# A change to a kernel

A Trainium2 kernel in raw Bass. Each change is traced through the code before it is run; then its result is given, and at the end why.

## The inputs

From the reference program:

~~~python
kernel_name = 'mk_flamingo_gated_d2_seqx_r8_6de8d7'
~~~

The reference program's inputs, by name, type and shape:

~~~text
x: float32 [16, 128, 256]
ctx_2048: float32 [16, 128, 256]
mask_Bx1x2048_fk1: float32 [16, 1, 256]
g_xattn: float32 [2]
g_ffn: float32 [2]
L0_xattn_time_decay: float32 [256]
L0_xattn_time_first: float32 [256]
L0_ffn_gate_w: float32 [704, 256]
L0_ffn_up_w: float32 [704, 256]
L0_ffn_down_w: float32 [256, 704]
L0_ffn_gate_s: float32 [704]
L0_ffn_up_s: float32 [704]
L0_ffn_down_s: float32 [256]
L1_xattn_Wq: float32 [128, 128]
L1_xattn_bq: float32 [128]
L1_xattn_Wk: float32 [128, 128]
L1_xattn_bk: float32 [128]
L1_xattn_Wv: float32 [128, 128]
L1_xattn_bv: float32 [128]
L1_ffn_Wg: float32 [256, 8]
L1_ffn_W1: float32 [8, 256, 352]
L1_ffn_W3: float32 [8, 256, 352]
L1_ffn_W2: float32 [8, 352, 256]
L1_ffn_sw1: float32 [256, 352]
L1_ffn_sw3: float32 [256, 352]
L1_ffn_sw2: float32 [352, 256]
~~~

## The kernel

This version passes the check below. Parts that the changes do not touch are left out, as marked.

~~~python
from contextlib import ExitStack
import concourse.bass as bass
from concourse import mybir
fp32 = mybir.dt.float32
bf16 = mybir.dt.bfloat16
u32 = mybir.dt.uint32
ALU = mybir.AluOpType
ACT = mybir.ActivationFunctionType
AX = mybir.AxisListType
P = 128
B, C = 16, 256
NG, GB = 4, 4
GT = GB * P
INTER = 704
NI = -(-INTER // P)
HEADS, HD = 16, 8
T = 256
NE, EH = 8, 352
NH = -(-EH // P)
CAP = B * P // NE
SLOTS = NE * CAP
NEG = 1000000.0
EPS = 1e-5
STACK = 60
def width(i, n):
    return min(P, n - i * P)
class Chain:
    def __init__(self, eng, sem, start=0):
        self.eng, self.sem, self.start, self.n = eng, sem, start, 0
    def do(self, ins):
        ins.then_inc(self.sem, 1)
        self.n += 1
        return self.n
    def wait(self, n=None):
        self.eng.wait_ge(self.sem, self.start + (self.n if n is None else n))
def flamingo_kernel(nc, x, ctx, mask, g_xattn, g_ffn, time_decay, time_first, gate_wT, up_wT, down_wT,
                    gate_s, up_s, down_s, wqT, bq, wkT, bk, wvT, bv, Wg, W1, W3, W2, sw1, sw3, sw2, out):
    stack_scr = nc.dram_tensor("stack_scr", [B, 2, STACK * HEADS, T], bf16).ap()
# ... lines 39 to 41 left out
    xt = x.rearrange("b p c -> p b c")
    ct = ctx.rearrange("b p c -> p b c")
    ot = out.rearrange("b p c -> p b c")
    with ExitStack() as keep:
# ... lines 46 to 49 left out
        psum = keep.enter_context(nc.psum_tensor("psum", [P, 8 * 512], fp32))
        bank = [psum[:, i * 512:(i + 1) * 512] for i in range(8)]
        X = sb("X", [P, B, C])
        ident = sb("ident", [P, P])
        tg = sb("tg", [P, 4])
        neghalf = sb("neghalf", [P, GB])
        stats = sb("stats", [P, GB, 6])
        mv = sb("mv", [P, GB, 2])
        veps = sb("veps", [P, GB])
# ... lines 59 to 72 left out
        gw = space_w[:, 0:2 * INTER].rearrange("p (h i) -> p h i", h=2)
        uw = space_w[:, 2 * INTER:4 * INTER].rearrange("p (h i) -> p h i", h=2)
        dw = space_w[:, 4 * INTER:].rearrange("p (i c) -> p i c", c=C)
        Z4 = space_w[:, 0:B * (C + 1)].rearrange("p (b c) -> p b c", c=C + 1)
        Z2 = space_a[:, 0, :].rearrange("p (b c) -> p b c", b=GB)
        ZT, TH, H1 = (space_a[:, i, :].rearrange("p (h t) -> p h t", h=2) for i in (1, 2, 3))
# ... lines 79 to 87 left out
        m_z4T = sem("m_z4T")
        m_zt = sem("m_zt")
        s_late = sem("s_late")
# ... lines 91 to 97 stand in the diff
            alone(ch.eng)
            for i in range(n):
                last = ch.do(ch.eng.bn_aggr(mv[:, i, :], stats[:, i, :]))
            ch.wait()
            return ch.eng.tensor_scalar(veps[:, 0:n], mv[:, 0:n, 1], EPS, None, ALU.add)
        def layer_norm_steps(ch, src, dst, n, s_var, s_rstd, nth):
            layer_norm_stats(ch, src, n).then_inc(s_var, 1)
            ch.eng.wait_ge(s_rstd, nth)
            for i in range(n):
                last = ch.eng.tensor_scalar(dst(i), src(i), mv[:, i, 0:1], rstd[:, i:i + 1],
                                            ALU.subtract, ALU.mult)
                if i < n - 1:
                    ch.do(last)
            return last
        LN_STEPS = lambda n: n + n + n - 1
        def power_step(eng, n, s_var, s_rstd, nth):
            eng.wait_ge(s_var, nth)
            eng.tensor_tensor(rstd[:, 0:n], veps[:, 0:n], neghalf[:, 0:n], ALU.pow).then_inc(s_rstd, 1)
# ... lines 116 to 131 left out
        def pool_power4(pool, g):
            pool.wait_ge(m_var, g + 1)
            pool.tensor_tensor(rstd4[:, GB * g:GB * (g + 1)], veps4[:, GB * g:GB * (g + 1)], neghalf[:, :],
                               ALU.pow).then_inc(m_rstd, 1)
# ... lines 136 to 142 left out
        def dve_turn4(dve, g, h, to):
            dve.wait_ge(m_z4T, 2 * g + h + 1)
            dve.tensor_copy(ZT4[:, h, GT * g:GT * (g + 1)], to).then_inc(m_zt, 1)
        with ExitStack() as part:
# ... lines 147 to 149 left out
            def sbw(name, shape, dt=fp32):
                return sb(name, shape, dt, wkv)
            def semp(name):
                return sem(name, part)
            at_one = []
            def primed(name):
                at_one.append(semp(name))
                return at_one[-1]
            hgs = sbp("hgs", [P, NI])
            hgu = sbp("hgu", [P, NI])
            HP = sbp("HP", [P, 8, GT])
            CV = sbw("CV", [P, GB, C])
            dsb = sbw("dsb", [P, C])
            gs = sbw("gs", [P, NI])
            us = sbw("us", [P, NI])
            gates = sbw("gates", [P, 4])
            td = sbw("td", [P, 2])
            tf = sbw("tf", [P, 2])
            tdx = sbw("tdx", [P, 2])
            decay = sbw("decay", [P, 2])
            upos = sbw("upos", [P, 2])
            uneg = sbw("uneg", [P, 2])
            steps01 = sbw("steps01", [P, GB, P])
            DEC = sbw("DEC", [P, 2, GT])
            mrow = sbw("mrow", [B, T])
            mtmp = sbw("mtmp", [B, 3, T])
# ... lines 176 to 181 stand in the diff
            PB = sbw("PB", [P, 2, GB, P])
            SA = sbw("SA", [P, 2, GT])
            SB = sbw("SB", [P, 2, GT])
            NUM = sbw("NUM", [P, 2, GT])
            DEN = sbw("DEN", [P, 2, GT])
            Y = sbw("Y", [P, 2, GT])
            s_ld = semp("s_ld")
            s_wts = semp("s_wts")
            s_x = semp("s_x")
# ... lines 191 to 194 left out
            s_dv0 = semp("s_dv0")
# ... lines 196 to 198 left out
            s_mp = semp("s_mp")
            s_zero = semp("s_zero")
            s_mst = semp("s_mst")
# ... lines 202 to 207 stand in the diff
            s_exp = semp("s_exp")
            s_pab = semp("s_pab")
            s_scan = semp("s_scan")
# ... lines 211 to 219 left out
            s_gu = semp("s_gu")
            s_th = semp("s_th")
            s_h = primed("s_h")
            s_dn = primed("s_dn")
            s_x2 = primed("s_x2")
            WB = [bank[4], bank[5]]
            DB = [bank[6], bank[7]]
            after_wkv = []
            def pe_wkv_in(pe, g, h):
                n = 2 * g + h
                if h == 0:
                    pe.wait_ge(s_z1, g + 1)
                    pe.wait_ge(s_x1, 2 * g)
                pe.wait_ge(s_exp, 2 * n)
                for b in range(GB):
                    last = pe.transpose(WB[0][:, b * P:(b + 1) * P], Z1[:, b, h * P:(h + 1) * P], ident[:])
                last.then_inc(s_kT, 1)
                if h == 0:
                    pe.wait_ge(s_c, 16 * (g + 1))
                pe.wait_ge(s_pab, 2 * n)
                for b in range(GB):
                    last = pe.transpose(WB[1][:, b * P:(b + 1) * P], CV[:, b, h * P:(h + 1) * P], ident[:])
                last.then_inc(s_vT, 1)
            def act_exps(act, g, h):
                act.wait_ge(s_kT, 2 * g + h + 1)
                act.wait_ge(s_y, 2 * g)
                kT = WB[0][:, :].rearrange("p (b t) -> p b t", b=GB)
                act.activation(EB[:, h, :, 1:P], kT[:, :, 1:P], ACT.Exp, bias=uneg[:, h:h + 1]).then_inc(s_exp, 1)
                act.activation(EA[:, h, :, 1:P], kT[:, :, 0:P - 1], ACT.Exp, bias=upos[:, h:h + 1]).then_inc(s_exp, 1)
            def dve_products(dve, g, h):
                n = 2 * g + h
                vT = WB[1][:, :].rearrange("p (b t) -> p b t", b=GB)
                dve.wait_ge(s_vT, 1 + n + 1)
                dve.wait_ge(s_exp, 2 * n + 2)
                dve.wait_ge(s_y, 2 * g)
                dve.tensor_tensor(PA[:, h, :, 1:P], EA[:, h, :, 1:P], vT[:, :, 0:P - 1], ALU.mult).then_inc(s_pab, 1)
                dve.tensor_tensor(PB[:, h, :, :], EB[:, h, :, :], vT, ALU.mult).then_inc(s_pab, 1)
            def dve_scans(dve, g, h):
                n = 2 * g + h
                flat = lambda t: t[:, h, :, :].rearrange("p b t -> p (b t)")
                dve.tensor_tensor_scan(out=SB[:, h, :], data0=DEC[:, h, :], data1=flat(EA), initial=0.0,
                                       op0=ALU.mult, op1=ALU.add).then_inc(s_scan, 1)
                dve.wait_ge(s_pab, 2 * n + 1)
                dve.tensor_tensor_scan(out=SA[:, h, :], data0=DEC[:, h, :], data1=flat(PA), initial=0.0,
                                       op0=ALU.mult, op1=ALU.add).then_inc(s_scan, 1)
            def pool_sums(pool, g, h):
                n = 2 * g + h
                flat = lambda t: t[:, h, :, :].rearrange("p b t -> p (b t)")
                pool.wait_ge(s_scan, 2 * n + 1)
                pool.tensor_tensor(DEN[:, h, :], SB[:, h, :], flat(EB), ALU.add).then_inc(s_den, 1)
                pool.wait_ge(s_scan, 2 * n + 2)
                pool.tensor_tensor(NUM[:, h, :], SA[:, h, :], flat(PB), ALU.add).then_inc(s_num, 1)
            def dve_recip(dve, g, h):
                dve.wait_ge(s_den, 2 * g + h + 1)
                dve.reciprocal(DEN[:, h, :], DEN[:, h, :]).then_inc(s_rec, 1)
            def pool_quot(pool, g, h):
                n = 2 * g + h
                pool.wait_ge(s_rec, n + 1)
                pool.wait_ge(s_num, n + 1)
                pool.wait_ge(s_yT, 2 * g)
                pool.tensor_tensor(Y[:, h, :], NUM[:, h, :], DEN[:, h, :], ALU.mult).then_inc(s_y, 1)
            def pe_wkv_out(pe, g):
                pe.wait_ge(s_y, 2 * g + 2)
                for k in range(2):
                    for b in range(2):
                        for h in range(2):
                            i = 2 * k + b
                            last = pe.transpose(WB[k][:, b * C + h * P:b * C + (h + 1) * P],
                                                Y[:, h, i * P:(i + 1) * P], ident[:])
                    last.then_inc(s_yT, 1)
            def dve_x1(dve, g):
                for k in range(2):
                    dve.wait_ge(s_yT, 2 * g + k + 1)
# ... lines 293 to 310 stand in the diff
                pe.wait_ge(s_h, 1 + NI * g)
                for h in range(2):
                    for b in range(GB):
                        last = pe.transpose(bank[h][:, b * P:(b + 1) * P], Z2[:, b, h * P:(h + 1) * P], ident[:])
                    last.then_inc(s_z2T, 1)
            def act_zt(act, g):
# ... lines 317 to 390 stand in the diff
                    with nc.allow_non_contiguous_dma(reason="small vectors"):
                        load_x(0)
                        sp.dma_start(mrow[:], mask).then_inc(s_mask, 16)
                        load_ctx(0)
                        for dst, src in small:
                            sp.dma_start(dst, src).then_inc(s_ld, 16)
                    sp.dma_start(gw[:, :, :], gate_wT.rearrange("(h p) i -> p h i", p=P)).then_inc(s_wts, 16)
# ... lines 398 to 404 stand in the diff
                                     (wsh1[:, :, :], sw1.rearrange("(h p) e -> p h e", p=P)),
                                     (wsh3[:, :, :], sw3.rearrange("(h p) e -> p h e", p=P)),
# ... lines 407 to 415 stand in the diff
                        return stack_scr[:, side, (48 + lo) * HEADS:(48 + hi) * HEADS, :]
                    def same(row, n):
                        return row.unsqueeze(1).broadcast_to([B, n * HEADS, T])
# ... lines 419 to 421 left out
                    rows = [(mask_rows(0, 0, 3), same(mparts[:, 0, 0, :], 3)), (mask_rows(0, 3, 5), same(mparts[:, 0, 1, :], 2)),
# ... lines 423 to 429 left out
                    for dst, src in rows:
                        sp.dma_start(dst, src).then_inc(s_mst, 16)
# ... lines 432 to 435 left out
                    for a in range(N_ZERO):
                        sp.dma_start(cz[a], zeros[:, 0:2 * C]).then_inc(s_zero, 16)
                    sp.wait_ge(s_mst, 16 * N_ROWS)
                    sp.wait_ge(s_zero, 2 * 16 * N_ZERO)
                @block.scalar
                def _(act):
                    act.wait_ge(s_ld, 16 * N_SMALL)
                    act.activation(tg[:], gates[:], ACT.Tanh).then_inc(s_act0, 1)
                    act.activation(tdx[:], td[:], ACT.Exp).then_inc(s_act0, 1)
                    act.wait_ge(s_act0, 2)
                    act.activation(decay[:], tdx[:], ACT.Exp, scale=-1.0).then_inc(s_act0, 1)
                    act.wait_ge(s_dv0, 2)
# ... lines 448 to 460 stand in the diff
                    pool.memset(neghalf[:], -0.5).then_inc(s_pool0, 1)
                    pool.memset(ident[:], 0.0).then_inc(s_pool0, 1)
# ... lines 463 to 468 left out
                    pool.memset(onesb[:], 1.0).then_inc(s_pool0, 1)
                    pool.memset(wgt[:, :, :], 0.0).then_inc(s_pool0, 1)
# ... lines 471 to 489 stand in the diff
                    pe.wait_ge(s_mask, 16)
                    for h in range(2):
                        last = pe.transpose(bank[7][:, h * B:(h + 1) * B], mrow[:, h * P:(h + 1) * P], ident[0:B, 0:B])
                    last.then_inc(s_mT, 1)
# ... lines 494 to 516 stand in the diff
                    def mask_part(r):
                        ch.wait()
# ... lines 519 to 524 left out
                        ch.do(dve.tensor_tensor(mtmp[:, :, :], mtmp[:, :, :], mparts[:, :, r, :], ALU.subtract))
                    mask_part(0)
# ... lines 527 to 538 stand in the diff
                        ch.do(dve.tensor_scalar(DEC[:, h, :], steps01[:, :, :].rearrange("p b t -> p (b t)"),
                                                decay[:, h:h + 1], None, ALU.mult))
                    ch.wait()
                    for h in range(2):
                        dve_products(dve, 0, h)
                        dve_scans(dve, 0, h)
# ... lines 545 to 578 stand in the diff
                def sbp(name, shape, dt=fp32):
                    return sb(name, shape, dt, att)
                def semp(name):
                    return sem(name, att)
                NS = GB
                HALF = HEADS // 2
                QKA = sbp("QKA", [P, NS, 2, HALF, T], bf16)
                VP = sbp("VP", [P, NS, 2, HEADS, 32])
# ... lines 587 to 590 left out
                PARTS = sbp("PARTS", [P, 6, T], bf16)
                VF = sbp("VF", [P, 2, P])
# ... lines 593 to 597 left out
                YA = sbp("YA", [P, 2, P])
# ... lines 599 to 653 left out
                def rows_of(h):
                    lo = 64 * (h // HALF)
# ... lines 656 to 658 left out
                def score(pe, k, n, tt, SBK):
                    rows, h = rows_of(head_of(n))
                    return pe.matmul(SBK[n % 2][:, tt * T:(tt + 1) * T], QKA[rows, k, 0, h, tt * P:(tt + 1) * P],
                                     QKA[rows, k, 1, h, :], start=True, stop=True)
                def score_T(pe, k, i, st, j):
                    rows, h = rows_of(4 * j + i)
# ... lines 665 to 733 left out
                def dve_stats(dve, ch, b, step):
# ... lines 735 to 740 left out
                    else:
                        ch.wait()
                        dve.tensor_scalar(veps[:, 0:1], mv[:, 0:1, 1], EPS, None, ALU.add).then_inc(a_var, 1)
                LN_COUNT = lambda b: 1 if isinstance(b, int) and b < GB else b - 2
                def dve_z3(dve, b):
# ... lines 746 to 749 left out
                    dve.tensor_scalar(Z3[:], xb(b), mv[:, n, 0:1], rstd[:, n:n + 1], ALU.subtract, ALU.mult).then_inc(a_z3, 1)
                def dve_vf(dve, b):
# ... lines 752 to 754 left out
                    dve.tensor_tensor(VF[:, :, :], MISC[:, 0:T].rearrange("p (s c) -> p s c", s=2),
                                      bvb[:, :].unsqueeze(1).broadcast_to([P, 2, P]), ALU.add).then_inc(a_vf, 1)
                def dve_reduce(dve, g, k, n, SBK=SBK):
# ... lines 758 to 761 left out
                    dve.tensor_reduce(MX[:, par, head_of(n), :], SBK[n % 2][:, :].rearrange("p (a s) -> p a s", a=2),
                                      axis=AX.X, op=ALU.max).then_inc(a_red, 1)
# ... lines 764 to 776 left out
                def dve_y(dve, ch, b):
                    ch.wait()
                    for tt in range(2):
                        dst = YA[:, tt, :].rearrange("p (j i d) -> p j i d", j=4, i=4)
                        src = yt[:, tt, 0, :].rearrange("p (j r) -> p j r", j=4)[:, :, 0:27]\
# ... lines 782 to 784 left out
                    dst = YA[:, :, :].rearrange("p t (j i d) -> p t j i d", j=4, i=4)[:, :, :, 3, :]
                    src = yt[:, :, 1, :].rearrange("p t (j r) -> p t j r", j=4)[:, :, :, 0:8]
                    dve.tensor_tensor(dst, src, RD[:, :, :, 3].unsqueeze(3).broadcast_to([P, 2, 4, 8]), ALU.mult)\
                        .then_inc(a_ya, 1)
                def dve_x3(dve, b):
                    dve.wait_ge(a_yo, b + 1)
                    dve.tensor_tensor(xb(b), xb(b), MISC[:, 0:T], ALU.add).then_inc(a_x3, 1)
# ... lines 792 to 794 left out
                def act_qk(act, b):
# ... lines 796 to 798 left out
                    for c in range(2):
                        act.activation(QK[:, c * T:(c + 1) * T], MISC[:, c * T:(c + 1) * T], ACT.Identity,
                                       bias=bqk[:, c:c + 1]).then_inc(a_qk, 1)
# ... lines 802 to 809 left out
                def act_nm(act, b):
# ... lines 811 to 813 left out
                    act.activation(NM[:], MISC[0:2 * HEADS, 0:P], ACT.Copy, scale=-1.0).then_inc(a_nm, 1)
# ... lines 815 to 824 left out
                def pool_masked(pool, g, k):
                    pool.wait_ge(a_qk, 2 * (GB * g + k) + 2)
                    pool.wait_ge(a_cx[k], 32 * (g + 1))
                    pool.tensor_tensor(QK2, QK2, MB[:, k, :].unsqueeze(1).broadcast_to([P, 2, T]), ALU.mult).then_inc(a_masked, 1)
                def pool_rest(pool, b, r):
                    pool.wait_ge(a_part, 2 * b + r + 1)
                    pool.tensor_tensor(QK2 if r == 0 else part_of(2), QK2, part_of(r), ALU.subtract).then_inc(a_rest, 1)
                def pool_vp(pool, g, k):
# ... lines 833 to 836 left out
                    for st in range(2):
                        for i in range(4):
                            lo = 9 * i if i < 3 else 0
                            dst = VP[:, k, st, :, :].rearrange("p (j i) c -> p j i c", i=4)[:, :, i, lo:lo + 8]
                            src = VF[:, st, :].rearrange("p (j i d) -> p j i d", j=4, i=4)[:, :, i, :]
# ... lines 842 to 860 left out
                def sp_ctx(sp, g, k):
                    sp.dma_start(CX[:, k, :], ctx[bass.ds(GB * g + k, 1), :, :].rearrange("b p c -> (b p) c")).then_inc(a_cx[k], 16)
                    sp.dma_start(MB[:, k, :], mask[bass.ds(GB * g + k, 1), :].broadcast_to([P, T])).then_inc(a_cx[k], 16)
                def sp_store(sp, g, k):
# ... lines 865 to 867 left out
                    to = stack_scr[bass.ds(b, 1), :, 0:6 * P, :].rearrange("o q (r c) t -> (o c) q r t", c=P)
                    for side, block, parts in ((0, 0, (0, 3)), (1, 0, (3, 6)), (0, 3, (0, 2)), (1, 3, (4, 6)),
                                               (0, 5, (0, 1)), (1, 5, (5, 6))):
                        lo, hi = parts
                        dst, src = to[:, side, block:block + hi - lo, :], PARTS[:, lo:hi, :]
                        sp.dma_start(dst, src).then_inc(a_scr, 16)
# ... lines 874 to 889 left out
                def sp_max_fill(sp, g, k):
                    sp.wait_ge(a_mscr, 16 * (GB * g + k + 1))
                    alone(sp)
                    for half in range(2):
                        lo = 64 * half + STACK - 3
# ... lines 895 to 901 left out
                def turns(eng, slot, ch, sem_, per_batch):
# ... lines 903 to 906 left out
                    group = lambda g: Chain(eng, sem_, after + per_batch * GB * (g - 1)) if ch else None
# ... lines 908 to 919 left out
                DB = [bank[2], bank[3]]
                G3 = NG - 1
                LN4, TURN4 = 3, 9
                with nc.Block() as block:
                    @block.sync
                    def _(sp):
# ... lines 926 to 953 left out
                        with sp.Fori(0, NG - 2) as g:
                            for k in range(3, 3 + GB):
                                sp_batch(*at(g, 0, k))
                        for b in range(GB * (NG - 2) + 3, B):
# ... lines 958 to 964 stand in the diff
                            act_tanh(act, G3, i)
                            if i == 0:
                                act_part(act, 0, 1)
                            elif i > 1:
# ... lines 969 to 975 left out
                        act.wait_ge(s_dn, 1 + 2 * NG)
# ... lines 977 to 1026 left out
                    def _(pe):
# ... lines 1028 to 1036 left out
                        def pair():
# ... lines 1038 to 1040 left out
                                pe.wait_ge(a_vf, AHEAD_V)
                                pe_mxT(pe, 0, 0)
                            if (b, p) == (1, 3):
# ... lines 1044 to 1050 stand in the diff
                                project(0)
                            if i == 5:
                                pair()
                            pe_gu(pe, G3, i, (1,))
                            if i == 5:
                                pair()
                            if i % 2 == 1:
# ... lines 1058 to 1065 stand in the diff
                        pe.wait_ge(a_red, 2 * HEADS)
                        def slot(_, g, k, p):
                            b = GB * g + k
# ... lines 1069 to 1073 left out
                            elif there(b):
# ... lines 1075 to 1112 left out
                    def _(dve):
# ... lines 1114 to 1124 left out
                        for i in range(NI):
                            if i == NI - 1:
                                reduces(0, 0, 4)
                            dve_h1(dve, fch, G3, i)
                            dve_h(dve, fch, G3, i)
                            if i % 2 == 1:
                                dve_vf(dve, i // 2)
# ... lines 1132 to 1140 stand in the diff
                            b = GB * g + k
                            if p == 0 and there(b, AHEAD_Q):
                                dve_stats(dve, ch, b + AHEAD_Q, 0)
# ... lines 1144 to 1170 left out
        with ExitStack() as part:
            def sbp(name, shape, dt=fp32):
                return sb(name, shape, dt, part)
            def semp(name):
                return sem(name, part)
            at_one = []
            def primed(name):
                at_one.append(semp(name))
# ... lines 1179 to 1203 left out
            TH = sbp("THs", [P, NH, GT])
            H1 = sbp("H1s", [P, NH, GT])
# ... lines 1206 to 1243 left out
            m_gath = [semp(f"m_gath{g}") for g in range(NG)]
# ... lines 1245 to 1247 left out
            with nc.Block() as block:
                @block.sync
                def _(sp):
# ... lines 1251 to 1290 left out
                    for g in range(NG):
                        sp.wait_ge(m_out, GB * g + GB)
                        sp.dma_start(ot[:, GB * g:GB * (g + 1), :], X[:, GB * g:GB * (g + 1), :]).then_inc(m_stored, 16)
                    sp.wait_ge(m_stored, 16 * NG)
                @block.gpsimd
                def _(pool):
# ... lines 1297 to 1302 left out
                    pool.iota(tok[:], pattern=[[P, B]], base=SLOTS, channel_multiplier=1).then_inc(m_pool, 1)
# ... lines 1304 to 1324 left out
                def _(act):
                    def tanh_shared(g, i, first=False):
# ... lines 1327 to 1330 left out
                        act.activation(TH[0:m, i, :], bank[2 * i][0:m, :], ACT.Tanh, scale=0.5).then_inc(m_th, 1)
# ... lines 1332 to 1374 left out
                def _(pe):
# ... lines 1376 to 1465 left out
                    def step(e2, s, last=False):
                        e = 2 * e2 + s
                        ahead = (e2 + (s + 1) // 2, (s + 1) % 2)
# ... lines 1469 to 1480 left out
                def _(dve):
# ... lines 1482 to 1556 left out
                    before = ch.n
# ... lines 1558 to 1588 left out
def kernel(**inputs):
# ... lines 1590 to 1610 left out
    for name, v in laid.items():
        arrays[f"in_{name}"] = _np.ascontiguousarray(v)
        args.append(nc.dram_tensor(f"in_{name}", v.shape, _mybir.dt.from_np(v.dtype), kind="ExternalInput").ap())
    args.append(nc.dram_tensor("out_x", (B, P, C), fp32, kind="ExternalOutput").ap())
# ... lines 1615 to 1617 left out
~~~

## The check

Each version is built for the chip and then run in the instruction-level simulator with its race detector on. The run must end, and the outputs must be finite and agree with the reference within bounds. A version can fail by a data race, a semaphore race, a deadlock, NaN or inf, wrong values, a read of memory that it has not written, or a refusal by the build. The simulator fills memory that was never written with NaN and refuses most reads of bytes that still belong to an earlier tile.

## Change 1, to the kernel above

~~~diff
--- before.py
+++ after.py
@@ -91,7 +91,7 @@
         s_alone = {e: sem(f"s_alone_{e}") for e in ("sp", "dve", "pe", "pool")}
         def alone(eng):
             eng.sem_inc(s_alone[{nc.sync: "sp", nc.vector: "dve", nc.tensor: "pe", nc.gpsimd: "pool"}[eng]], 1)
-        def layer_norm_stats(ch, src, n):
+        def layer_norm_stats(ch, src, n, stats=stats, mv=mv, veps=veps):
             for i in range(n):
                 last = ch.do(ch.eng.bn_stats(stats[:, i, :], src(i)))
             ch.wait(last)
@@ -176,6 +176,12 @@
             mparts = sbw("mparts", [B, 3, 3, T], bf16)
             onesb = sbw("onesb", [B, T], bf16)
             Z1 = sbw("Z1", [P, GB, C])
+            stats1 = sbw("stats1", [P, GB, 6])
+            mv1 = sbw("mv1", [P, GB, 2])
+            veps1 = sbw("veps1", [P, GB])
+            negm1 = sbw("negm1", [P, GB])
+            rstd1 = sbw("rstd1", [P, GB])
+            shift1 = sbw("shift1", [P, GB])
             EA = sbw("EA", [P, 2, GB, P])
             EB = sbw("EB", [P, 2, GB, P])
             PA = sbw("PA", [P, 2, GB, P])
@@ -202,6 +208,11 @@
             s_dvech = semp("s_dvech")
             s_var1 = semp("s_var1")
             s_rstd1 = semp("s_rstd1")
+            s_shift1 = semp("s_shift1")
+            s_gate = semp("s_gate")
+            s_xr = semp("s_xr")
+            s_var2 = semp("s_var2")
+            s_rstd2 = semp("s_rstd2")
             s_z1 = semp("s_z1")
             s_kT = semp("s_kT")
             s_vT = primed("s_vT")
@@ -293,18 +304,41 @@
                     xs = X[:, bass.ds(GB * g + 2 * k, 2), :].rearrange("p b c -> p (b c)")
                     dve.scalar_tensor_tensor(out=xs, in0=WB[k][:, :], scalar=tg[:, 0:1], in1=xs,
                                              op0=ALU.mult, op1=ALU.add).then_inc(s_x1, 1)
-            CH1 = 2 * LN_STEPS(GB) + NI
+            CH1 = 2 * GB + LN_STEPS(GB) + NI
+            CH1_LAST = LN_STEPS(GB) + NI
             xt_tile = lambda g: (lambda i: X[:, bass.ds(GB * g + i, 1), :].rearrange("p b c -> p (b c)"))
-            def dve_ln1(dve, ch, g):
-                dve.wait_ge(s_x, 16 * (g + 1))
-                dve.wait_ge(s_kT, 2 * g)
-                layer_norm_steps(ch, xt_tile(g), lambda i: Z1[:, i, :], GB, s_var1, s_rstd1, 2 * g + 1)\
-                    .then_inc(s_z1, 1)
+            def dve_stats1(dve, ch, g):
+                if isinstance(g, int) and g == 0:
+                    dve.wait_ge(s_x, 16)
+                else:
+                    dve.wait_ge(s_xr, 16 * (NG - 1))
+                last = layer_norm_stats(ch, xt_tile(g), GB, stats1, mv1, veps1)
+                last.then_inc(s_var1, 1)
+                dve.tensor_scalar(negm1[:, :], mv1[:, :, 0], -1.0, None, ALU.mult).then_inc(s_var1, 1)
+            def dve_z1(dve, g):
+                dve.wait_ge(s_rstd1, g + 1)
+                for i in range(GB):
+                    last = dve.tensor_scalar(Z1[:, i, :], xt_tile(g)(i), mv1[:, i, 0:1], rstd1[:, i:i + 1],
+                                             ALU.subtract, ALU.mult)
+                last.then_inc(s_z1, 1)
+            def pool_rstd1(pool, g):
+                pool.wait_ge(s_var1, 2 * g + 2)
+                pool.tensor_tensor(rstd1[:, :], veps1[:, :], neghalf[:, 0:GB], ALU.pow).then_inc(s_rstd1, 1)
+            def pool_shift1(pool, g):
+                pool.wait_ge(s_rstd1, g + 1)
+                pool.tensor_tensor(shift1[:, :], negm1[:, :], rstd1[:, :], ALU.mult).then_inc(s_shift1, 1)
+            def act_z1(act, g):
+                act.wait_ge(s_shift1, g)
+                act.wait_ge(s_kT, 2 * g)
+                for i in range(GB):
+                    last = act.activation(Z1[:, i, :], xt_tile(g)(i), ACT.Identity, bias=shift1[:, i:i + 1],
+                                          scale=rstd1[:, i:i + 1])
+                last.then_inc(s_z1, 1)
             def dve_ln2(dve, ch, g):
                 dve.wait_ge(s_x1, 2 * g + 2)
                 dve.wait_ge(s_z2T, 2 * g)
                 alone(dve)
-                layer_norm_steps(ch, xt_tile(g), lambda i: Z2[:, i, :], GB, s_var1, s_rstd1, 2 * g + 2)\
+                layer_norm_steps(ch, xt_tile(g), lambda i: Z2[:, i, :], GB, s_var2, s_rstd2, g + 1)\
                     .then_inc(s_z2, 1)
             def pe_z2T(pe, g):
                 pe.wait_ge(s_z2, g + 1)
@@ -317,74 +351,84 @@
                 for h in range(2):
                     act.wait_ge(s_z2T, 2 * g + h + 1)
                     act.activation(ZT[:, h, :], bank[h][:, :], ACT.Copy).then_inc(s_zt, 1)
+            HALF_I = INTER - (NI - 1) * P
+            HALF_T = GT // 2
             def pe_gu(pe, g, i, sides=(0, 1)):
-                m = width(i, INTER)
                 for side in sides:
                     if i == 0 and side == 0:
                         pe.wait_ge(s_zt, 2 * g + 2)
                     if i >= 2 and side == 0:
                         pe.wait_ge(s_h, 1 + NI * g + i - 1)
+                    to, w = bank[2 * (i % 2) + side], (gw, uw)[side]
                     for h in range(2):
-                        last = pe.matmul(bank[2 * (i % 2) + side][0:m, :], (gw, uw)[side][:, h, i * P:i * P + m],
-                                         ZT[:, h, :], start=(h == 0), stop=(h == 1))
-                    if side == 1:
-                        last.then_inc(s_gu, 1)
+                        if i < NI - 1:
+                            last = pe.matmul(to[:, :], w[:, h, i * P:(i + 1) * P], ZT[:, h, :], start=(h == 0), stop=(h == 1))
+                            continue
+                        for f in range(2):
+                            last = pe.matmul(to[HALF_I * f:HALF_I * (f + 1), 0:HALF_T], w[:, h, i * P:INTER],
+                                             ZT[:, h, HALF_T * f:HALF_T * (f + 1)], start=(h == 0), stop=(h == 1))
+                    last.then_inc((s_gate, s_gu)[side], 1)
+            def columns(i):
+                return slice(0, HALF_T if i == NI - 1 else GT)
             def act_tanh(act, g, i):
-                m = width(i, INTER)
-                act.wait_ge(s_gu, NI * g + i + 1)
-                act.activation(TH[0:m, i % 2, :], bank[2 * (i % 2)][0:m, :], ACT.Tanh,
-                               scale=hgs[0:m, i:i + 1]).then_inc(s_th, 1)
+                n = columns(i)
+                act.wait_ge(s_gate, NI * g + i + 1)
+                act.activation(TH[:, i % 2, n], bank[2 * (i % 2)][:, n], ACT.Tanh, scale=hgs[:, i:i + 1]).then_inc(s_th, 1)
             def dve_h1(dve, ch, g, i):
-                m = width(i, INTER)
+                n = columns(i)
                 dve.wait_ge(s_th, NI * g + i + 1)
-                ch.do(dve.scalar_tensor_tensor(out=H1[0:m, i % 2, :], in0=TH[0:m, i % 2, :], scalar=1.0,
-                                               in1=bank[2 * (i % 2)][0:m, :], op0=ALU.add, op1=ALU.mult))
+                ch.do(dve.scalar_tensor_tensor(out=H1[:, i % 2, n], in0=TH[:, i % 2, n], scalar=1.0,
+                                               in1=bank[2 * (i % 2)][:, n], op0=ALU.add, op1=ALU.mult))
             def dve_h(dve, ch, g, i):
-                m = width(i, INTER)
+                n = columns(i)
                 if i == 0:
                     dve.wait_ge(s_dn, 1 + 2 * g)
+                dve.wait_ge(s_gu, NI * g + i + 1)
                 ch.wait()
-                dve.scalar_tensor_tensor(out=HP[0:m, i, :], in0=H1[0:m, i % 2, :], scalar=hgu[0:m, i:i + 1],
-                                         in1=bank[2 * (i % 2) + 1][0:m, :], op0=ALU.mult,
+                dve.scalar_tensor_tensor(out=HP[:, i, n], in0=H1[:, i % 2, n], scalar=hgu[:, i:i + 1],
+                                         in1=bank[2 * (i % 2) + 1][:, n], op0=ALU.mult,
                                          op1=ALU.mult).then_inc(s_h, 1)
-            def pe_down(pe, g, t, DB, between=None):
+            def pe_down(pe, g, j, DB, between=None):
                 ahead = 0 if between else 1
-                if t == 0:
+                if j == 0:
                     pe.wait_ge(s_x2, 1 + 2 * g)
-                for i in range(NI):
-                    if t == 0 and i in (0, NI - 1):
-                        pe.wait_ge(s_h, 1 + NI * g + (NI - ahead if i == 0 else NI))
-                    m = width(i, INTER)
-                    last = pe.matmul(DB[t // 2][:, (t % 2) * C:(t % 2 + 1) * C], HP[0:m, i, t * P:(t + 1) * P],
-                                     dw[0:m, i, :], start=(i == 0), stop=(i == NI - 1))
-                    if between and i % 2 == 0:
-                        between()
-                if t % 2 == 1:
-                    last.then_inc(s_dn, 1)
+                    pe.wait_ge(s_h, 1 + NI * g + NI - ahead)
+                to = [DB[f][:, j * C:(j + 1) * C] for f in range(2)]
+                for f in range(2):
+                    t = 2 * f + j
+                    for i in range(NI - 1):
+                        pe.matmul(to[f], HP[:, i, t * P:(t + 1) * P], dw[:, i, :], start=(i == 0), stop=False)
+                        if between and i % 2 == 0:
+                            between()
+                if j == 0:
+                    pe.wait_ge(s_h, 1 + NI * g + NI)
+                for f in range(2):
+                    rows = slice(HALF_I * f, HALF_I * (f + 1))
+                    last = pe.matmul(to[f], HP[rows, NI - 1, j * P:(j + 1) * P], dw[rows, NI - 1, :], start=False, stop=True)
+                    if j == 1:
+                        last.then_inc(s_dn, 1)
             def dve_x2(dve, g, DB, ks=(0, 1)):
                 for k in ks:
                     dve.wait_ge(s_dn, 1 + 2 * g + k + 1)
                     xs = X[:, bass.ds(GB * g + 2 * k, 2), :].rearrange("p b c -> p (b c)")
                     dve.scalar_tensor_tensor(out=xs, in0=DB[k][:, :], scalar=tg[:, 2:3], in1=xs,
                                              op0=ALU.mult, op1=ALU.add).then_inc(s_x2, 1)
-            N_SMALL, N_ROWS, N_ZERO = 13, 14, SLOTS // P // 2
+            N_SMALL, N_ROWS, N_ZERO = 15, 14, SLOTS // P // 2
             with nc.Block() as block:
                 @block.sync
                 def _(sp):
                     for primed_sem in at_one:
                         sp.sem_inc(primed_sem, 1)
-                    def load_x(g):
-                        sp.dma_start(X[:, bass.ds(GB * g, GB), :], xt[:, bass.ds(GB * g, GB), :]).then_inc(s_x, 16)
+                    def load_x(g, landed=s_x):
+                        sp.dma_start(X[:, bass.ds(GB * g, GB), :], xt[:, bass.ds(GB * g, GB), :]).then_inc(landed, 16)
                     def load_ctx(g):
                         sp.dma_start(CV[:, :, :], ct[:, bass.ds(GB * g, GB), :]).then_inc(s_c, 16)
                     small = [(gates[:, 0:2], g_xattn.partition_broadcast(P)), (gates[:, 2:4], g_ffn.partition_broadcast(P)),
                              (td[:], time_decay), (tf[:], time_first),
                              (gs[:, 0:NI - 1], gate_s[0:(NI - 1) * P].rearrange("(i p) -> p i", p=P)),
                              (us[:, 0:NI - 1], up_s[0:(NI - 1) * P].rearrange("(i p) -> p i", p=P)),
-                             (gs[0:width(NI - 1, INTER), NI - 1:NI],
-                              gate_s[(NI - 1) * P:INTER].rearrange("(p a) -> p a", a=1)),
-                             (us[0:width(NI - 1, INTER), NI - 1:NI],
-                              up_s[(NI - 1) * P:INTER].rearrange("(p a) -> p a", a=1)),
+                             *[(dst[HALF_I * f:HALF_I * (f + 1), NI - 1:NI], src[(NI - 1) * P:INTER].rearrange("(p a) -> p a", a=1))
+                               for dst, src in ((gs, gate_s), (us, up_s)) for f in range(2)],
                              (dsb[:], down_s.partition_broadcast(P)), (bvb[:], bv.partition_broadcast(P)),
                              (bqk[:, 0:1], bq), (bqk[:, 1:2], bk), (wq[:], wqT)]
                     assert len(small) == N_SMALL
@@ -398,7 +442,12 @@
                     sp.dma_start(uw[:, :, :], up_wT.rearrange("(h p) i -> p h i", p=P)).then_inc(s_wts, 16)
                     n5 = (NI - 1) * P
                     sp.dma_start(dw[:, 0:NI - 1, :], down_wT[0:n5, :].rearrange("(i p) c -> p i c", p=P)).then_inc(s_wts, 16)
-                    sp.dma_start(dw[0:INTER - n5, NI - 1, :], down_wT[n5:INTER, :]).then_inc(s_wts, 16)
+                    for f in range(2):
+                        sp.dma_start(dw[HALF_I * f:HALF_I * (f + 1), NI - 1, :], down_wT[n5:INTER, :]).then_inc(s_wts, 16)
+                    sp.wait_ge(s_vT, 1 + 2)
+                    load_ctx(1)
+                    for g in range(1, NG):
+                        load_x(g, s_xr)
                     sp.wait_ge(s_pool0, 10)
                     for dst, src in ((wk[:], wkT), (wv[:], wvT),
                                      (wgt[:, :, 0:NE], Wg.rearrange("(h p) e -> p h e", p=P)),
@@ -407,9 +456,8 @@
                                      (wsh2[:, 0:2, :], sw2[0:2 * P, :].rearrange("(i p) c -> p i c", p=P)),
                                      (wsh2[0:EH - 2 * P, 2, :], sw2[2 * P:EH, :])):
                         sp.dma_start(dst, src).then_inc(s_late, 16)
-                    with sp.Fori(1, NG) as g:
+                    with sp.Fori(2, NG) as g:
                         sp.wait_ge(s_vT, 1 + 2 * g)
-                        load_x(g)
                         load_ctx(g)
                     sp.wait_ge(s_mp, 1)
                     def mask_rows(side, lo, hi):
@@ -448,13 +496,23 @@
                     act.wait_ge(s_pool0, 5)
                     act_exps(act, 0, 0)
                     act_exps(act, 0, 1)
-                    act.wait_ge(s_dv0, 4)
-                    with act.Fori(0, NG - 1) as g:
-                        act_zt(act, g)
+                    act.wait_ge(s_dv0, 3)
+                    act_z1(act, 1)
+                    act_exps(act, 1, 0)
+                    act_zt(act, 0)
+                    def act_group(g, last):
                         for i in range(NI):
                             act_tanh(act, g, i)
-                            if i < 2:
-                                act_exps(act, g + 1, i)
+                            if i == 0:
+                                act_exps(act, g + 1, 1)
+                            if i == 3 and not last:
+                                act_z1(act, g + 2)
+                        if not last:
+                            act_exps(act, g + 2, 0)
+                        act_zt(act, g + 1)
+                    with act.Fori(0, NG - 2) as g:
+                        act_group(g, False)
+                    act_group(NG - 2, True)
                     act.wait_ge(s_late, 16 * 7)
                 @block.gpsimd
                 def _(pool):
@@ -471,19 +529,28 @@
                     pool.wait_ge(s_pool0, 10)
                     pool.affine_select(out=ident[:], in_=ident[:], compare_op=ALU.not_equal, fill=1.0, base=0,
                                        pattern=[[-1, P]], channel_multiplier=1).then_inc(s_id, 1)
-                    power_step(pool, GB, s_var1, s_rstd1, 1)
+                    pool_rstd1(pool, 0)
                     for h in range(2):
                         pool_sums(pool, 0, h)
                     for h in range(2):
                         pool_quot(pool, 0, h)
-                    power_step(pool, GB, s_var1, s_rstd1, 2)
-                    with pool.Fori(0, NG - 1) as g:
-                        power_step(pool, GB, s_var1, s_rstd1, 2 * g + 3)
-                        for h in range(2):
-                            pool_sums(pool, g + 1, h)
-                        for h in range(2):
-                            pool_quot(pool, g + 1, h)
-                        power_step(pool, GB, s_var1, s_rstd1, 2 * g + 4)
+                    pool_rstd1(pool, 1)
+                    pool_shift1(pool, 1)
+                    power_step(pool, GB, s_var2, s_rstd2, 1)
+                    pool_sums(pool, 1, 0)
+                    def pool_group(g, last):
+                        pool_quot(pool, g + 1, 0)
+                        pool_sums(pool, g + 1, 1)
+                        if not last:
+                            pool_rstd1(pool, g + 2)
+                            pool_shift1(pool, g + 2)
+                        pool_quot(pool, g + 1, 1)
+                        power_step(pool, GB, s_var2, s_rstd2, g + 2)
+                        if not last:
+                            pool_sums(pool, g + 2, 0)
+                    with pool.Fori(0, NG - 2) as g:
+                        pool_group(g, False)
+                    pool_group(NG - 2, True)
                 @block.tensor
                 def _(pe):
                     pe.wait_ge(s_id, 1)
@@ -494,23 +561,31 @@
                     for h in range(2):
                         pe_wkv_in(pe, 0, h)
                     pe_wkv_out(pe, 0)
-                    pe.wait_ge(s_wts, 64)
-                    with pe.Fori(0, NG - 1) as g:
-                        pe_z2T(pe, g)
+                    pe.wait_ge(s_wts, 80)
+                    pe_wkv_in(pe, 1, 0)
+                    pe_z2T(pe, 0)
+                    def pe_group(g, last):
                         for i in range(NI):
                             pe_gu(pe, g, i)
-                            if i < 2:
-                                pe_wkv_in(pe, g + 1, i)
-                        pe.wait_ge(s_dv0, 6)
+                            if i == 0:
+                                pe_wkv_in(pe, g + 1, 1)
+                            if i == NI - 2:
+                                pe_wkv_out(pe, g + 1)
+                        pe.wait_ge(s_dv0, 4)
                         pe.wait_ge(s_mT2, 1)
-                        for t in range(GB):
-                            if t == 2:
-                                pe_wkv_out(pe, g + 1)
-                            pe_down(pe, g, t, DB)
+                        pe_down(pe, g, 0, DB)
+                        if not last:
+                            pe_wkv_in(pe, g + 2, 0)
+                        pe_z2T(pe, g + 1)
+                        pe_down(pe, g, 1, DB)
+                    with pe.Fori(0, NG - 2) as g:
+                        pe_group(g, False)
+                    pe_group(NG - 2, True)
                 @block.vector
                 def _(dve):
                     ch = Chain(dve, s_dvech)
-                    dve_ln1(dve, ch, 0)
+                    dve_stats1(dve, ch, 0)
+                    dve_z1(dve, 0)
                     dve.wait_ge(s_mask, 16)
                     for j, (mul, add) in enumerate(((-NEG, 0.0), (NEG, -NEG), (-1.0, 1.0))):
                         ch.do(dve.tensor_scalar(mtmp[:, j, :], mrow[:], mul, add, ALU.mult, ALU.add))
@@ -527,12 +602,9 @@
                     dve.wait_ge(s_ld, 16 * N_SMALL)
                     dve.tensor_scalar(upos[:], tf[:], 0.0, -1.0, ALU.max, ALU.mult).then_inc(s_dv0, 1)
                     dve.tensor_scalar(uneg[:], tf[:], 0.0, None, ALU.min).then_inc(s_dv0, 1)
-                    m = width(NI - 1, INTER)
-                    for lo, hi, q in ((0, NI - 1, P), (NI - 1, NI, m)):
-                        dve.tensor_scalar(hgs[0:q, lo:hi], gs[0:q, lo:hi], 0.5, None, ALU.mult).then_inc(s_dv0, 1)
-                    dve.wait_ge(s_dv0, 4)
-                    for lo, hi, q in ((0, NI - 1, P), (NI - 1, NI, m)):
-                        ch.do(dve.tensor_tensor(hgu[0:q, lo:hi], hgs[0:q, lo:hi], us[0:q, lo:hi], ALU.mult))
+                    dve.tensor_scalar(hgs[:], gs[:], 0.5, None, ALU.mult).then_inc(s_dv0, 1)
+                    dve.wait_ge(s_dv0, 3)
+                    ch.do(dve.tensor_tensor(hgu[:], hgs[:], us[:], ALU.mult))
                     dve.wait_ge(s_act0, 3)
                     dve.wait_ge(s_pool0, 10)
                     for h in range(2):
@@ -545,34 +617,45 @@
                     for h in range(2):
                         dve_recip(dve, 0, h)
                     mask_part(1)
+                    dve_stats1(dve, ch, 1)
                     dve_x1(dve, 0)
                     dve_ln2(dve, ch, 0)
                     mask_part(2)
+                    dve_products(dve, 1, 0)
+                    dve_scans(dve, 1, 0)
                     dve.wait_ge(s_mT, 1)
                     dve.tensor_copy(maskT[:, :, :].rearrange("p h b -> p (h b)"), bank[7][:, 0:2 * B]).then_inc(s_mT2, 1)
-                    dve.wait_ge(s_wts, 64)
-                    dve.tensor_tensor(dw[:, 0:NI - 1, :], dw[:, 0:NI - 1, :],
-                                      dsb[:, :].unsqueeze(1).broadcast_to([P, NI - 1, C]), ALU.mult).then_inc(s_dv0, 1)
-                    dve.tensor_tensor(dw[0:m, NI - 1, :], dw[0:m, NI - 1, :], dsb[0:m, :], ALU.mult).then_inc(s_dv0, 1)
+                    dve.wait_ge(s_wts, 80)
+                    dve.tensor_tensor(dw[:, :, :], dw[:, :, :], dsb[:, :].unsqueeze(1).broadcast_to([P, NI, C]),
+                                      ALU.mult).then_inc(s_dv0, 1)
                     ch.do(dve.tensor_scalar(wq[:], wq[:], HD ** -0.5, None, ALU.mult))
                     ch.do(dve.tensor_scalar(bqk[:, 0:1], bqk[:, 0:1], HD ** -0.5, None, ALU.mult))
                     before = ch.n
-                    with dve.Fori(0, NG - 1) as g:
-                        ch = Chain(dve, s_dvech, before + CH1 * g)
-                        dve_ln1(dve, ch, g + 1)
+                    def dve_group(ch, g, last):
+                        dve_recip(dve, g + 1, 0)
                         for i in range(NI):
                             dve_h1(dve, ch, g, i)
                             dve_h(dve, ch, g, i)
-                            if i < 2:
-                                dve_products(dve, g + 1, i)
-                                dve_scans(dve, g + 1, i)
-                            elif i in (2, NI - 1):
-                                dve_recip(dve, g + 1, i // 3)
-                        dve_x1(dve, g + 1)
+                            if i == 0:
+                                dve_products(dve, g + 1, 1)
+                                dve_scans(dve, g + 1, 1)
+                            if i == 1 and not last:
+                                dve_stats1(dve, ch, g + 2)
+                            if i == 2:
+                                dve_recip(dve, g + 1, 1)
+                            if i == 4:
+                                dve_x1(dve, g + 1)
                         dve_ln2(dve, ch, g + 1)
+                        if not last:
+                            dve_products(dve, g + 2, 0)
+                            dve_scans(dve, g + 2, 0)
                         dve_x2(dve, g, DB)
-                        assert ch.n == CH1
-                    after_wkv.append(before + CH1 * (NG - 1))
+                        assert ch.n == (CH1_LAST if last else CH1)
+                    with dve.Fori(0, NG - 2) as g:
+                        dve_group(Chain(dve, s_dvech, before + CH1 * g), g, False)
+                    before += CH1 * (NG - 2)
+                    dve_group(Chain(dve, s_dvech, before), NG - 2, True)
+                    after_wkv.append(before + CH1_LAST)
                     dve.wait_ge(s_x2, 1 + 2 * (NG - 1))
             wkv.close()
             with ExitStack() as att:
@@ -958,7 +1041,6 @@
                             sp_batch(*divmod(b, GB))
                     @block.scalar
                     def _(act):
-                        act_zt(act, G3)
                         act_qk(act, 0)
                         act_part(act, 0, 0)
                         for i in range(NI):
@@ -1044,7 +1126,6 @@
                                 pe.wait_ge(a_nm, 1)
                                 pe_proj_k(pe, 0, AHEAD_V)
                                 pe_proj_q(pe, 0, AHEAD_V)
-                        pe_z2T(pe, G3)
                         for i in range(NI):
                             pe_gu(pe, G3, i, (0,))
                             if i == 0:
@@ -1058,8 +1139,8 @@
                                 values(i // 2)
                             elif i > 0:
                                 project(i // 2)
-                        for t in range(GB):
-                            pe_down(pe, G3, t, DB, pair)
+                        for j in range(2):
+                            pe_down(pe, G3, j, DB, pair)
                         while pairs:
                             pair()
                         pe.wait_ge(s_x2, 1 + 2 * NG)
@@ -1132,9 +1213,8 @@
                             elif i > 0:
                                 dve_z3(dve, i // 2 + 1)
                         reduces(0, 4, 16)
-                        dve_x2(dve, G3, DB, (0,))
                         reduces(1, 0, 12)
-                        dve_x2(dve, G3, DB, (1,))
+                        dve_x2(dve, G3, DB)
                         reduces(1, 12, 16)
                         dve.wait_ge(a_mg, 1)
                         def slot(ch, g, k, p):
~~~

### Trace

1. The hunks in diff order:
- `layer_norm_stats` takes buffers as arguments.
- New tiles `stats1` to `shift1`; five new semaphores.
- `dve_ln1` becomes `dve_stats1`, `dve_z1`, `pool_rstd1`, `pool_shift1` and `act_z1`; `dve_ln2` moves to `s_var2`/`s_rstd2`.
- `pe_gu`, `act_tanh`, `dve_h1` and `dve_h` fold the last 64-row chunk to 128 partitions by 256 columns; `s_gate` is split from `s_gu`.
- `pe_down` runs by column half `j` over both DB banks.
- Loads: 15 small, 5 weight; X groups 1 to 3 on `s_xr`; ctx(1) early.
- All five engine programs are re-pipelined, with the last trip peeled.
- Attention phase: `act_zt(G3)` and `pe_z2T(G3)` removed, `pe_down` over `j`, one joined `dve_x2`.

2. Stats buffers. `negm1` reads `mv1` after the helper's `ch.wait()`, so the DVE read-after-write is closed. `s_var1` gains 2 per group and pool waits `2 * g + 2`: 2, 4, 6, 8. `s_rstd1` is `g + 1`. `s_shift1` skips group 0, so `act_z1(1)` waits 1, and in trip g the wait g+2 meets the (g+2)th shift.

3. Can `dve_stats1(g+2)` overwrite `veps1` or `negm1` while pool reads group g+1? At i=1 DVE has passed `dve.wait_ge(s_exp, 2 * n + 2)` for (g+1,1). That exp followed `s_kT`, then `s_z1`, then `act_z1(g+1)`, which waited for the shift. Pool's overwrite of `rstd1` comes after `pool_sums(g+1,1)`, which also follows ACT's reads. For group 1, `rstd1` was read by `dve_z1(0)`, and DVE posts `s_var1`=4 later on a strict FIFO queue. All ordered.

4. Z1 and X. `s_z1` is 1 from DVE, then 2, 3, 4 from ACT. The increments have two engines, but ACT's first waits `s_kT` 2, which PE posts only after meeting `s_z1` 1; no ambiguity. The same wait protects Z1 from overwrite. X groups 1 to 3 land on `s_xr`, waited only at its full 48, so a partial DMA count cannot satisfy it. ACT reaches X through `s_shift1` behind that wait. `dve_x1(g)` follows Z1's reader through `s_yT`.

5. Loads. The small list is 2+2+2+4+2+2+1 = 15. `gs[64*f:64*(f+1), 5]` fills all 128 rows, so `hgs[:]` reads written bytes. Weights: gw, uw, dw and two dw tails make 5×16 = 80. `s_dv0` becomes upos, uneg, hgs, dw = 4, and the waits are 2, 3 and 4. `load_ctx(1)` waits `s_vT` 3 (primed 1 plus two), so CV is free; the loop takes 5 and 7.

6. `pe_gu` at i=5: HALF_I = 704−640 = 64, HALF_T = 256. For h=0 two starting matmuls write partitions 0–63 and 64–127 of bank 2 (or 3), then h=1 accumulates. Does one start clear the other's bits? The Trainium skill's PSUM page states the clear is per bank and written quadrant, and groups in different quadrants are independent. Different column tiles may use one bank. Every element read by `[:, 0:256]` is written.

7. `pe_down`: t = 2f+j, and the tail uses `HP[rows, 5, j*P:(j+1)*P]`, token 256f+128j = 128t, matching the fold; `dw` is duplicated on rows 64–127. The tail's row tiles 0–63 and 64–127 go to DB[0] and DB[1], distinct banks, so the row-tile collision does not arise. The j=1 start clears bits in a bank whose j=0 group has finished. `s_dn` gains 2 at j=1, as `dve_x2` (1+2g+k+1) and `dve_h` (1+2g) expect. The early partial read of HP waits 5 chunks, and `s_h` 6 precedes the tail.

8. Gate/up bank reuse: the gate for i≥2 waits `s_h` of i−2, so TH and both banks are free. `dve_h` waits `s_gu` before the up bank. `pe_z2T(g+1)` writes banks 0 and 1 after `s_h` 1+6(g+1). Next `pe_gu` at i=0 waits `s_zt`; ZT's overwrite follows `s_z2T`, posted after PE's own in-order reads.

9. Deadlock, prologue: `dve_stats1(1)` needs `s_xr`, which SP issues after `s_vT` 3; that needs only group 0. Pool then does rstd1(1), shift1(1), the ln2 power; ACT gives `s_z1` 2; PE runs `pe_wkv_in(1, 0)`; DVE products (1,0) follow ln2(0). No cycle.

10. Trip g: DVE recip(g+1,0) needs pool_sums(g+1,0), issued before the group. At i=0 products need PE's wkv_in(g+1,1), after gu(0). Pool's rstd1(g+2) needs stats at i=1; quot(g+1,1) needs recip at i=2. PE's wkv_out at i=4 needs that quot; gu(4) needs only `s_h` of i=2. `dve_x1` at i=4 gets `s_yT` before gu(5). Then down(g,0), wkv_in(g+2,0), z2T(g+1), down(g,1) match ACT's exps(g+2,0), zt(g+1) and DVE's ln2, products, x2. The last trip drops the g+2 parts everywhere.

11. WB, EA/EB, SA/SB: wkv_in(h=0) waits `s_x1` 2g, exps and products wait `s_y` 2g, and scans follow the products, so old readers are done. Chain counts: 8+11+6 = 25 = CH1; last 17 = CH1_LAST.

12. Attention phase: zt reaches 8 in the peeled trip, meeting `pe_gu(G3, 0)`. Does the joined `dve_x2` stall PE? `between` fires 3 times per t, 12 in all, plus 2 at i=5: 14. If a pair is two heads, as `reduces(0, 0, 4)` at i=5 suggests, 28 heads precede `s_dn`, exactly 16+12 reduces. DB is banks 2 and 3 there, and all `s_h` is awaited first. The body of `pair` is left out.

13. Tile growth is 192 bytes per partition; semaphore growth is five, with the total left out. Operands are legal: pool uses SBUF only, ACT takes fp32 `[P, 1]` scale and bias.

14. No fault is established. The riskiest new access is the interleaved folded accumulation in one bank, closed by the quadrant split; next, ACT's Z1 write, closed by `act.wait_ge(s_kT, 2 * g)`. The remaining doubt is the omitted lines. The forecast is a pass.

Verdict before the run: it passes the check (chance of passing: 82 in 100).

### Result

The version passed the check.

## Why change 1 passed

A near version failed with a semaphore race:

~~~text
SemaphoreRace: DVE (I-782) waits for semaphore $113 s_x >= 32, which can be met by SP (I-81) (incremented it to 32) and also by SP (I-83) (incremented it to 64): on hardware the wait may pass after either.
~~~

From that version to this one:

~~~diff
--- before.py
+++ after.py
@@ -211,4 +211,5 @@
             s_shift1 = semp("s_shift1")
             s_gate = semp("s_gate")
+            s_xr = semp("s_xr")
             s_var2 = semp("s_var2")
             s_rstd2 = semp("s_rstd2")
@@ -308,5 +309,8 @@
             xt_tile = lambda g: (lambda i: X[:, bass.ds(GB * g + i, 1), :].rearrange("p b c -> p (b c)"))
             def dve_stats1(dve, ch, g):
-                dve.wait_ge(s_x, 16 * (g + 1))
+                if isinstance(g, int) and g == 0:
+                    dve.wait_ge(s_x, 16)
+                else:
+                    dve.wait_ge(s_xr, 16 * (NG - 1))
                 last = layer_norm_stats(ch, xt_tile(g), GB, stats1, mv1, veps1)
                 last.then_inc(s_var1, 1)
@@ -416,6 +420,6 @@
                     for primed_sem in at_one:
                         sp.sem_inc(primed_sem, 1)
-                    def load_x(g):
-                        sp.dma_start(X[:, bass.ds(GB * g, GB), :], xt[:, bass.ds(GB * g, GB), :]).then_inc(s_x, 16)
+                    def load_x(g, landed=s_x):
+                        sp.dma_start(X[:, bass.ds(GB * g, GB), :], xt[:, bass.ds(GB * g, GB), :]).then_inc(landed, 16)
                     def load_ctx(g):
                         sp.dma_start(CV[:, :, :], ct[:, bass.ds(GB * g, GB), :]).then_inc(s_c, 16)
@@ -444,5 +448,5 @@
                     load_ctx(1)
                     for g in range(1, NG):
-                        load_x(g)
+                        load_x(g, s_xr)
                     sp.wait_ge(s_pool0, 10)
                     for dst, src in ((wk[:], wkT), (wv[:], wvT),
~~~

The place most easily broken is the early load of the X groups. The new loop issues `load_x(g, s_xr)` for groups 1 to 3 with no wait between the three DMAs.

In the near version all three added to `s_x`, and the group 1 statistics waited `16 * (g + 1)` = 32. The message says that wait could be met by I-81, which brought `s_x` to 32, or by I-83, which brought it to 64; these are likely the loads of groups 1 and 3.

The Trainium skill's DMA page states the same hazard: with DMAs in flight on one semaphore, completions of a later one can fill the count for an earlier one.

Here `s_x` carries group 0 alone, waited at 16. The other groups use `s_xr`, whose only wait is `dve.wait_ge(s_xr, 16 * (NG - 1))` = 48, the sum of all three loads, so no partial count passes. `isinstance(g, int) and g == 0` sends group 1 and the loop's g+2 to that wait.

The kernel before the change shared `s_x` safely: `load_x(g)` came after `sp.wait_ge(s_vT, 1 + 2 * g)`, and that count needs `s_z1` of group g−1, which follows the DVE's wait for that group's X.

The trace in hindsight. The forecast was right. Step 4 decided it: `s_xr` is "waited only at its full 48", which matches 16 × 3 and the one printed wait, so the near version's fault was closed by its true reason. Step 14 ranked other accesses as riskiest, though the near failure lay in step 4's place.

Step 1 is wrong on one point: the SP loop keeps its last trip, `sp.Fori(2, NG)`, and only its first, `load_ctx(1)`, is taken out in front; the other four engines peel the last trip. Recounted: 15 small loads, 80 for the weights, chain counts 25 and 17, 192 bytes, 12 + 2 = 14 pairs, and 4 + 12 + 12 = 28 reduces.

Step 12 rested on the left-out body of `pair`, and step 13 on a semaphore total left out. The pass settles both for the simulator and the build; a run on the chip was not run.

To carry over. When loads that were held apart by waits are issued back to back on one semaphore, check that each wait on it asks for the full sum of the increments issued, save those ordered after the wait or after the increments it counts, or that separately awaited loads have separate semaphores.
